# A change to a kernel

A Trainium2 kernel in raw Bass. Each change is traced through the code before it is run; then its result is given, and at the end why.

## The inputs

The reference program's inputs, by name, type and shape:

~~~text
x: float32 [8, 512, 512]
ctx_1024: float32 [8, 77, 512]
mask_Bx1xSxS2_ik1: int32 [8, 1, 512, 77]
L0_xattn_Wv: float32 [32, 32]
L0_xattn_Wk: float32 [32, 32]
L0_xattn_Wq: float32 [32, 32]
L0_xattn_Wo: float32 [512, 512]
L0_xattn_bo: float32 [512]
L0_ffn_w1: float32 [2048, 512]
L0_ffn_conv_w: float32 [2048, 1, 3]
L0_ffn_conv_b: float32 [2048]
L0_ffn_w2: float32 [512, 2048]
L1_xattn_Wq: float32 [1024, 512]
L1_xattn_bq: float32 [1024]
L1_xattn_Wk: float32 [1024, 512]
L1_xattn_bk: float32 [1024]
L1_xattn_Wv: float32 [1024, 512]
L1_xattn_bv: float32 [1024]
L1_xattn_Wo: float32 [512, 1024]
L1_ffn_moe_router: float32 [512, 8]
L1_ffn_moe_w13: float32 [8, 512, 2048]
L1_ffn_moe_w2: float32 [8, 1024, 512]
~~~

## The kernel

This version passes the check below. Parts that the changes do not touch are left out, as marked.

~~~python
from contextlib import ExitStack
import numpy as np
import concourse.bass as bass
from concourse import mybir
F32 = mybir.dt.float32
BF16 = mybir.dt.bfloat16
F16 = mybir.dt.float16
I32 = mybir.dt.int32
U32 = mybir.dt.uint32
ALU = mybir.AluOpType
ACT = mybir.ActivationFunctionType
AX = mybir.AxisListType
P = 128
B, S, D = 8, 512, 512
# ... lines 15 to 17 left out
NT = B * TPS
# ... lines 19 to 26 left out
class Chain:
    def __init__(self, engine, sem, base=0):
        self.engine, self.sem, self.base, self.n = engine, sem, base, 0
    def __call__(self, instruction):
        self.n += 1
        instruction.then_inc(self.sem, 1)
        self.engine.wait_ge(self.sem, self.base + self.n)
def at_least(engine, sem, value):
    if not (isinstance(value, int) and value <= 0):
        engine.wait_ge(sem, value)
# ... lines 37 to 48 left out
class Core:
    def __init__(self, nc, stack):
        sb = lambda name, shape, dt: stack.enter_context(nc.sbuf_tensor(name, shape, dt))
# ... lines 52 to 57 left out
        self.ident_bf = sb("ident_bf", [P, P], BF16)
def row_stats(nc, core, stats, rows, chain, t):
    chain(nc.vector.bn_stats(stats[:, :], rows))
    chain(nc.vector.tensor_copy(core.stats[:, t, :], stats[:, :]))
def norm_on_dve(nc, dve, core, chain, variance_ready, root_ready):
# ... lines 63 to 65 left out
    nc.vector.tensor_tensor(gap, st[:, :, 1], st[:, :, 4], ALU.subtract)
# ... lines 67 to 72 left out
    chain(nc.vector.reciprocal(core.rstd[:, :], root))
# ... lines 74 to 82 left out
def context(nc, core, x_in, w, bv_row, keys0, values0, keys1_out, values1_out):
    QUARTERS = 4
    per = NT // QUARTERS
    DH = 32
# ... lines 87 to 90 left out
    with ExitStack() as stack:
        sb = lambda name, shape, dt=F32: stack.enter_context(nc.sbuf_tensor("c_" + name, shape, dt))
        sem = stack.enter_context(Signals(nc, "c_"))
# ... lines 94 to 156 left out
        def _(pool):
            for a in (wv_bd, wkq_bd, core.ident, core.ident_bf):
# ... lines 159 to 163 left out
            for m in (core.ident, core.ident_bf):
# ... lines 165 to 213 left out
        def _(dve):
# ... lines 215 to 224 left out
            for u in range(in_layer0, len(products)):
                if u in after:
                    q = after[u]
                    dve.wait_ge(x_in_sb[q], 16)
                    with dve.Fori(0, per) as i:
                        t = i + q * per
                        row_stats(nc, core, stats, core.x[:, t, :], Chain(dve, steps, 2 * t), t)
                kind, n, i, lo, hi = products[u]
                src = bank[u % BANKS]
                if kind == "keys":
                    dve.wait_ge(product_copied, u + 1)
                    nc.vector.scalar_tensor_tensor(keys[1][:, 1, i, lo:hi], src[:, 0:hi - lo], bk[:, i:i + 1],
                                                   keys[1][:, 0, i, lo:hi], ALU.add, ALU.subtract
# ... lines 238 to 243 left out
def attention0(nc, core, keys, values, w):
    CH = 4
    ROWS_OF = 4
    DH = P // ROWS_OF
    SCALE = float(1.0 / np.sqrt(np.float32(D)))
    QUARTER = CH * KEYS
    with ExitStack() as stack:
        sb = lambda name, shape, dt=F32: stack.enter_context(nc.sbuf_tensor("a0_" + name, shape, dt))
        pb = lambda name, shape, dt=F32: stack.enter_context(nc.psum_tensor("a0_" + name, shape, dt))
        sem = lambda name: stack.enter_context(nc.semaphore("a0_" + name))
# ... lines 254 to 264 left out
        scores = [pb(f"scores{h}", [P, 2, 512]) for h in range(2)]
        ring = [pb(f"ring{i}", [P, 512]) for i in range(3)]
        out = pb("out", [P, 512])
# ... lines 268 to 273 left out
        out_ready = sem("out_ready"); out_added = sem("out_added"); stats_made = sem("stats_made")
# ... lines 275 to 298 left out
        def _(pool):
            pool.wait_ge(bo_in, 16)
            for t in range(NT):
                for half in range(2):
                    now = heads(e[:, t % 2, half, :])
                    pool.wait_ge(inverted, 2 * t + half + 1)
                    nc.gpsimd.tensor_tensor(now, now, total[:, t % 2, half, :].unsqueeze(2).broadcast_to(
# ... lines 306 to 309 left out
        def _(pe):
# ... lines 311 to 321 left out
            def score_half(t, half):
# ... lines 323 to 325 left out
                for c in range(CH):
                    for g in range(2):
                        rows = slice((2 * half + g) * DH, (2 * half + g + 1) * DH)
                        last = nc.tensor.matmul(scores[half][:, g, c * KEYS:(c + 1) * KEYS],
                                                xn_t[rows, t % 2, c, :], keys[rows, c, b * KEYS:(b + 1) * KEYS],
# ... lines 331 to 350 left out
            def output(t):
                pe.wait_ge(unit_copied, unit["mix", t] + 1)
                if t >= 1:
                    pe.wait_ge(out_added, t)
                for c in range(CH):
                    last = nc.tensor.matmul(out[:, :], mixed_t[:, t % 2, c, :], wo[:, c, :],
                                            start=(c == 0), stop=(c == CH - 1))
                last.then_inc(out_ready, 1)
            turn(0)
            for step in range(NT + 3):
# ... lines 361 to 370 left out
                if step >= 3:
                    output(step - 3)
# ... lines 373 to 376 left out
        def _(act):
# ... lines 378 to 403 left out
            def mixed(t):
                u = unit["mix", t]
                act.wait_ge(unit_ready, u + 1)
                if t >= 2:
                    act.wait_ge(out_ready, t - 1)
# ... lines 409 to 428 left out
        def _(dve):
            norm_on_dve(nc, dve, core, Chain(dve, steps), variance_ready, root_ready)
# ... lines 431 to 433 left out
            def shift(t, half):
# ... lines 435 to 441 left out
                nc.vector.tensor_tensor(grouped(now), raw, bias[:, t, :].unsqueeze(1).unsqueeze(1).broadcast_to(
                    [P, 2, CH, KEYS]), ALU.add).then_inc(biased, 1)
                dve.wait_ge(biased, 2 * t + half + 1)
                nc.vector.tensor_reduce(top[:, half, :], heads(now), AX.X, ALU.max).then_inc(topped, 1)
                dve.wait_ge(topped, 2 * t + half + 1)
                nc.vector.tensor_tensor(heads(now), heads(now), top[:, half, :].unsqueeze(2).broadcast_to(
                    [P, HALF, KEYS]), ALU.subtract).then_inc(shifted, 1)
            def invert(t, half):
# ... lines 450 to 453 left out
                nc.vector.tensor_reduce(sums, heads(e[:, t % 2, half, :]), AX.X, ALU.add).then_inc(summed, 1)
                dve.wait_ge(summed, 2 * t + half + 1)
                nc.vector.reciprocal(sums, sums).then_inc(inverted, 1)
            def add(t):
                dve.wait_ge(bo_added, t + 1)
                dve.wait_ge(out_ready, t + 1)
# ... lines 460 to 476 left out
def attention1(nc, core, plan, w):
    CH = 8
    HPC = H // CH
    DH = P // HPC
# ... lines 481 to 484 left out
    E = EXPERTS
# ... lines 486 to 491 left out
    with ExitStack() as stack:
        sb = lambda name, shape, dt=F32: stack.enter_context(nc.sbuf_tensor("a1_" + name, shape, dt))
        pb = lambda name, shape, dt=F32: stack.enter_context(nc.psum_tensor("a1_" + name, shape, dt))
        sem = lambda name: stack.enter_context(nc.semaphore("a1_" + name))
# ... lines 496 to 507 left out
        before = sb("before", [P, P], BF16)
# ... lines 509 to 512 left out
        slot_i = sb("slot_i", [P, SLOTS], I32)
        slot_f = sb("slot_f", [P, SLOTS])
# ... lines 515 to 522 left out
        rows = plan.rows_f
# ... lines 524 to 527 left out
        slot_e = sb("slot_e", [1, 2, SLOTS])
        first_f = plan.first
        jump = plan.jump
# ... lines 531 to 538 left out
        mixed_t = deep[1][:, 0:MC * D].rearrange("p (t a c n) -> p t a c n", t=2, a=2, c=CH)
        xn_t = deep[1][:, MC * D:2 * MC * D].rearrange("p (a k n) -> p a k n", a=2, k=KD)
        late = [deep[1][:, MC * D:2 * MC * D].rearrange("p (t a n) -> p t a n", t=SENT, a=2),
# ... lines 542 to 544 left out
        above_end = e[0:1, 0, :, :].rearrange("p h n -> p (h n)")[:, 0:SLOTS * (E - 1)].rearrange(
            "p (s x) -> p s x", x=E - 1)
        jumps = e[0:1, 1, :, :].rearrange("p h n -> p (h n)")[:, 0:SLOTS * (E - 1)].rearrange(
# ... lines 548 to 550 left out
        scores = [pb(f"scores{h}", [P, 2, 512]) for h in range(2)]
        ring = [pb(f"ring{i}", [P, 512]) for i in range(3)]
        out = pb("out", [P, 512])
# ... lines 554 to 563 left out
        out_ready = sem("out_ready"); out_added = sem("out_added"); stats_made = sem("stats_made")
# ... lines 565 to 659 left out
        def _(pool):
# ... lines 661 to 664 left out
            nc.gpsimd.iota(slot_i[:, :], pattern=[[1, SLOTS]], base=0, channel_multiplier=0).then_inc(constants, 1)
# ... lines 666 to 674 left out
            def split(t):
# ... lines 676 to 685 left out
                nc.gpsimd.tensor_tensor(row_of(t)[:, 1, :], xn[:, n % 2, :], row_of(t)[:, 0, :], ALU.subtract
                                        ).then_inc(sent_made, 1)
            def scatter(t):
                pool.wait_ge(sent_made, t + 1)
                for c in range(2):
                    pool.indirect_dma_start(
                        out=w["sorted_x"], out_offset=bass.IndirectOffsetOnAxis(ap=plan.rows[:, c, t:t + 1], axis=0),
                        in_=row_of(t).rearrange("p a d -> p (a d)"), in_offset=None
                    ).then_inc(late_out if t >= LATE else sent_out[t % SENT], 16)
            for step in range(STEPS):
                for half in range(2 if step < NT else 0):
                    now = heads(e[:, step % 2, half, :])
                    pool.wait_ge(inverted, 2 * step + half + 1)
                    nc.gpsimd.tensor_tensor(now, now, total[:, step % 2, half, :].unsqueeze(2).broadcast_to(
# ... lines 700 to 709 left out
                for n in chunks_at.get(step, ()):
                    parts = weight_parts(plan, 0, n)
                    pool.wait_ge(chunk_high, n + 1)
                    nc.gpsimd.tensor_tensor(parts[1], raw_chunk(n), parts[0], ALU.subtract).then_inc(chunk_low, 1)
# ... lines 714 to 717 left out
        def _(pe):
# ... lines 719 to 774 left out
            def score_half(t, half):
# ... lines 776 to 781 left out
                for cc in range(PER):
                    c = PER * half + cc
                    for a, d in PRODUCTS:
                        for g in range(HPC):
                            rows = slice(g * DH, (g + 1) * DH)
                            last = nc.tensor.matmul(scores[half][:, g, cc * KEYS:(cc + 1) * KEYS],
                                                    query[b % 2][rows, a, c, i * P:(i + 1) * P],
                                                    keys[rows, b % 2, d, c, :],
# ... lines 790 to 814 left out
            def output(t):
                pe.wait_ge(unit_low, low[unit["mix", t, 1]])
                if t >= 1:
                    pe.wait_ge(out_added, t)
                for c in range(CH):
                    for a, d in PRODUCTS:
                        last = nc.tensor.matmul(out[:, :], mixed_t[:, t % 2, a, c, :], wo[:, d, c, :],
                                                start=(c == 0 and a == d == 0),
                                                stop=(c == CH - 1 and (a, d) == PRODUCTS[-1]))
                last.then_inc(out_ready, 1)
# ... lines 825 to 829 left out
            for step in range(STEPS):
# ... lines 831 to 846 left out
                if 3 <= step < NT + 3:
                    output(step - 3)
# ... lines 849 to 858 left out
        def _(act):
# ... lines 860 to 921 left out
            def mixed(t, m):
                u = unit["mix", t, m]
                act.wait_ge(unit_ready, u + 1)
                if t >= 2 and m == 0:
                    act.wait_ge(out_ready, t - 1)
# ... lines 927 to 986 left out
            nc.scalar.activation(plan.weights[:, 1, :], gap[:, :], ACT.Exp).then_inc(ratio_made, 1)
            act.wait_ge(ratio_made, 1)
        @block.vector
        def _(dve):
            norm_on_dve(nc, dve, core, Chain(dve, steps), variance_ready, root_ready)
            def turned_rest(t):
# ... lines 993 to 995 left out
                rows = xn_t[:, :, :, i * P:(i + 1) * P]
                nc.vector.tensor_tensor(rows[:, 1, :, :], bank(u)[:, :].rearrange("p (k n) -> p k n", k=KD),
                                        rows[:, 0, :, :], ALU.subtract).then_inc(unit_low, 1)
            def projected_rest(b, c):
                u = unit["query", b, c]
                dve.wait_ge(unit_copied, copied[u])
                nc.vector.scalar_tensor_tensor(query[b % 2][:, 1, c, :], bank(u)[:, :], bq[:, c:c + 1],
                                               query[b % 2][:, 0, c, :], ALU.add, ALU.subtract
                                               ).then_inc(unit_low, 1)
            def mixed_rest(t, m):
# ... lines 1006 to 1008 left out
                nc.vector.tensor_tensor(parts[:, 1, :, :], bank(u)[:, :].rearrange("p (c n) -> p c n", c=PER),
                                        parts[:, 0, :, :], ALU.subtract).then_inc(unit_low, 1)
            def shift(t, half):
# ... lines 1012 to 1014 left out
                nc.vector.tensor_reduce(tops, raw, AX.X, ALU.max).then_inc(topped, 1)
# ... lines 1016 to 1018 left out
                nc.vector.tensor_tensor(grouped(e[:, t % 2, half, :]), raw,
                                        tops.unsqueeze(3).broadcast_to([P, 2, PER, KEYS]), ALU.subtract
                                        ).then_inc(shifted, 1)
            def invert(t, half):
# ... lines 1023 to 1026 left out
                nc.vector.tensor_reduce(sums, heads(e[:, t % 2, half, :]), AX.X, ALU.add).then_inc(summed, 1)
                dve.wait_ge(summed, 2 * t + half + 1)
                nc.vector.reciprocal(sums, sums).then_inc(inverted, 1)
            def add(t):
                dve.wait_ge(out_ready, t + 1)
# ... lines 1032 to 1034 left out
            routed = Chain(dve, route_steps)
            def moments(g):
# ... lines 1037 to 1041 left out
                nc.vector.tensor_tensor(distance, st[:, :, 1], st[:, :, 4], ALU.subtract)
# ... lines 1043 to 1047 left out
            def norms(g):
# ... lines 1049 to 1052 left out
                routed(nc.vector.reciprocal(rstd, root))
# ... lines 1054 to 1065 left out
            def choose(g):
                n = len(GROUPS[g])
                tiles = slice(GROUPS[g][0], GROUPS[g][-1] + 1)
                across = lambda a: a.unsqueeze(2).broadcast_to([P, n, E])
                orders = order[:, :].unsqueeze(1).broadcast_to([P, n, E])
                now, found = logits[:, 0:n, :], mark[:, 0:n, :]
                for c in range(2):
                    routed(nc.vector.tensor_reduce(best[:, c, tiles], now, AX.X, ALU.max))
                    routed(nc.vector.tensor_tensor(found, now, across(best[:, c, tiles]), ALU.is_equal))
                    routed(nc.vector.tensor_tensor(found, found, orders, ALU.mult))
                    routed(nc.vector.tensor_reduce(rank[:, 0:n], found, AX.X, ALU.max))
                    routed(nc.vector.tensor_tensor(chosen[:, c, 0:n, :], orders, across(rank[:, 0:n]), ALU.is_equal))
# ... lines 1078 to 1087 left out
            def rows_of(g):
# ... lines 1089 to 1100 left out
                for c in range(2):
                    routed(nc.vector.tensor_tensor(mark[:, 0:n, :], chosen[:, c, 0:n, :], run[:, 0:n, :], ALU.mult))
                    routed(nc.vector.tensor_reduce(rows[:, c, tiles], mark[:, 0:n, :], AX.X, ALU.add))
                nc.vector.tensor_copy(plan.rows[:, :, tiles], rows[:, :, tiles]).then_inc(rows_made, 1)
            def slots():
                nc.vector.tensor_tensor(gap[:, :], best[:, 1, :], best[:, 0, :], ALU.subtract).then_inc(gap_made, 1)
                dve.wait_ge(rows_made, len(GROUPS))
                routed(nc.vector.tensor_tensor(upto[:, :], upto[:, :], first_f[:, :], ALU.subtract))
                routed(nc.vector.tensor_scalar(slots_of[:, :], upto[:, :], P - 1.0, 1.0 / P, ALU.add, ALU.mult))
                routed(nc.vector.tensor_scalar(slots_of[:, :], slots_of[:, :], (P - 1.0) / (2 * P), MAGIC,
                                               ALU.subtract, ALU.add))
                routed(nc.vector.tensor_scalar(slots_of[:, :], slots_of[:, :], MAGIC, 1.0, ALU.subtract, ALU.max))
                nc.vector.tensor_scalar(jump[:, :], slots_of[:, :], -float(P), float(REGION), ALU.mult, ALU.add)
# ... lines 1114 to 1121 left out
                over = lambda a: a[0:1, 0:E - 1].unsqueeze(1).broadcast_to([1, SLOTS, E - 1])
                nc.vector.tensor_copy(plan.ends[:, :], ends[:, at, :])
                routed(nc.vector.tensor_tensor(above_end, slot_f[0:1, :].unsqueeze(2).broadcast_to([1, SLOTS, E - 1]),
                                               over(ends[:, at, :]), ALU.is_ge))
                routed(nc.vector.tensor_tensor(jumps, above_end, over(jump), ALU.mult))
                routed(nc.vector.tensor_reduce(slot_e[:, 0, :], above_end, AX.X, ALU.add))
                routed(nc.vector.tensor_reduce(slot_e[:, 1, :], jumps, AX.X, ALU.add))
                routed(nc.vector.scalar_tensor_tensor(slot_e[:, 1, :], slot_f[0:1, :], float(P), slot_e[:, 1, :],
                                                      ALU.mult, ALU.add))
                routed(nc.vector.tensor_copy(plan.expert[0:1, :], slot_e[:, 0, :]))
# ... lines 1132 to 1134 left out
            for k in range(KD):
                dve.wait_ge(weights_high, k + 1)
                nc.vector.tensor_tensor(wq[:, 1, k, :], raw_q[:, k, :], wq[:, 0, k, :], ALU.subtract
# ... lines 1138 to 1141 left out
            for c in range(CH):
                projected_rest(0, c)
                if c % 2:
                    dve.wait_ge(weights_high, KD + c // 2 + 1)
                    nc.vector.tensor_tensor(wo[:, 1, c - 1:c + 1, :], raw_o[:, c - 1:c + 1, :],
                                            wo[:, 0, c - 1:c + 1, :], ALU.subtract).then_inc(weights_low, 1)
            routed(nc.vector.tensor_reduce(sums[:, :], core.ident[:, :].rearrange("p (j m) -> p m j", m=SPREAD)[:, 0:E, :],
                                           AX.X, ALU.add))
# ... lines 1150 to 1184 left out
def ffn(nc, core, w, hidden, w1_in):
# ... lines 1186 to 1194 left out
    with ExitStack() as stack:
        sb = lambda name, shape, dt=F32: stack.enter_context(nc.sbuf_tensor("f_" + name, shape, dt))
        pb = lambda name, shape, dt=F32: stack.enter_context(nc.psum_tensor("f_" + name, shape, dt))
        sem = stack.enter_context(Signals(nc, "f_"))
# ... lines 1199 to 1232 left out
        product = [pb(f"product{i}", [P, 512]) for i in range(2)]
        out = [pb(f"out{i}", [P, 512]) for i in range(TPS)]
        front = pb("front", [P, 2, 512], F16)
        scales_bank = pb("scales_bank", [P, 512])
# ... lines 1237 to 1265 left out
        def _(sp):
# ... lines 1267 to 1272 left out
            for f in range(FILLS):
                sp.wait_ge(left_added, HC * f + 1)
                part = w["sorted_x"][f * blocks * P:(f + 1) * blocks * P, :]
                sp.dma_start(part.rearrange("(s p) d -> p s d", p=P),
                             zero_row[:, :].unsqueeze(1).broadcast_to([P, blocks, 2 * D])).then_inc(w["cleared"], 16)
# ... lines 1278 to 1305 left out
        def _(pe):
# ... lines 1307 to 1310 left out
            def flip(n, pair):
                pe.wait_ge(rounding, TPS * n + 2 * pair + 2)
                at_least(pe, front_copied, TPS // 2 * n + pair)
# ... lines 1314 to 1318 left out
            def scales_row(n):
                pe.wait_ge(wide_made, n + 1)
                at_least(pe, row2_copied, n - 1)
# ... lines 1322 to 1338 left out
            def first(b, j, parity):
                at_least(pe, scaled_down, HC * b + j - 1)
# ... lines 1341 to 1344 left out
            first(0, 0, 0)
            first(0, 1, 0)
            def iteration(b, parity, has_middle, has_back, has_front):
                done = b - 1
                def second(j):
                    if not has_back or j < 0:
                        return
                    if j == 0:
                        pe.wait_ge(columns_copied, 1)
                        at_least(pe, out_added, TPS * done)
                        for i in range(TPS):
                            nc.tensor.matmul(out[i][:, :], minus[:, :], w2_sums[:, :], start=True, stop=False)
                    pe.wait_ge(rounded, HC * done + j + 1)
# ... lines 1358 to 1362 left out
                for j in range(HC + LAG):
                    if has_middle and j + 2 < HC:
                        first(b, j + 2, parity)
                    elif has_front and HC <= j + 2 < HC + 2:
                        if j + 2 == HC:
                            pe.wait_ge(front_copied, TPS // 2 * (b + 2))
                        first(b, j + 2, 1 - parity)
# ... lines 1370 to 1374 left out
                if has_middle:
                    pe.wait_ge(tops_made, b + 1)
                    at_least(pe, row_copied, b + 1 + has_front)
# ... lines 1378 to 1388 left out
        def _(act):
            norm_on_act(nc, act, core, variance_ready, root_ready)
            def normed(n, i):
                t = TPS * n + i
                at_least(act, front_ready, TPS // 2 * n)
# ... lines 1394 to 1399 left out
            def copy_row(n, parity):
                act.wait_ge(row_ready, n + 1)
                at_least(act, scaled_down, HC * (n - 1))
                nc.scalar.activation(down_row[:, parity, :], scales_bank[:, :], ACT.Copy, scale=mean[:, 0:1]
                                     ).then_inc(row_copied, 1)
            def copy_front(n, pair, parity):
                at_least(act, product_ready, HC * (n - 1))
# ... lines 1407 to 1425 left out
            def taps(b, j):
                act.wait_ge(scaled_down, HC * b + j + 1)
                at_least(act, hidden_made, HC * b + j + 1 - BUF)
# ... lines 1429 to 1433 left out
            def iteration(b, parity, has_middle, has_back, has_front):
                done = b - 1
                def silu(j):
                    act.wait_ge(right_added, HC * b + j + 1)
                    if has_back:
                        act.wait_ge(hq_used, HC * done + j + 1)
                    nc.scalar.activation(hidden[:, j, :], y[:, j % BUF, :], ACT.Silu).then_inc(hidden_made, 1)
                def round_up(j):
                    if has_back:
                        act.wait_ge(scaled_up, HC * done + j + 1)
# ... lines 1444 to 1467 left out
                if has_middle:
                    act.wait_ge(row2_ready, b + 1)
                    at_least(act, scaled_up, HC * b)
# ... lines 1471 to 1473 left out
        def _(dve):
            norm_on_dve(nc, dve, core, Chain(dve, steps), variance_ready, root_ready)
            chain = Chain(dve, steps, NORM_STEPS)
            def ternary(i, arrived, weights):
                flat = weights[:, :, :].rearrange("p c n -> p (c n)")
                dve.wait_ge(arrived, 16)
                nc.vector.tensor_reduce(sums[:, i:i + 1], raw[i], AX.X, ALU.add, apply_absolute_value=True
# ... lines 1481 to 1484 left out
                chain(nc.vector.reciprocal(inv_mean[:, i:i + 1], mean[:, i:i + 1]))
                chain(nc.vector.tensor_scalar(raw[i], raw[i], inv_mean[:, i:i + 1], MAGIC, ALU.mult, ALU.add))
                chain(nc.vector.tensor_scalar(raw[i], raw[i], MAGIC, 1.0, ALU.subtract, ALU.min))
                nc.vector.tensor_scalar(flat, raw[i], -1.0, None, ALU.max).then_inc(weights_made, 1)
            def scales(n):
                norm = Chain(dve, norm_steps, 3 * n)
                dve.wait_ge(xn_made, TPS * (n + 1))
                at_least(dve, wide_made, n)
                at_least(dve, rounding, TPS * n)
                norm(nc.vector.tensor_reduce(top[:, :], xn[:, :, :], AX.X, ALU.max, apply_absolute_value=True))
                norm(nc.vector.tensor_scalar(top[:, :], top[:, :], SMALLEST, None, ALU.max))
                norm(nc.vector.reciprocal(up[:, :], top[:, :]))
                nc.vector.tensor_scalar(up[:, :], up[:, :], FULL, None, ALU.mult).then_inc(up_made, 1)
                at_least(dve, row2_ready, n - 1)
                nc.vector.tensor_scalar(wide[:, :, :], top[:, :].unsqueeze(2).broadcast_to([P, TPS, P]),
# ... lines 1500 to 1504 left out
            def scale_down(b, j, parity):
                dve.wait_ge(product_ready, HC * b + j + 1)
                at_least(dve, taps_made, HC * b + j + 1 - BUF)
                at_least(dve, left_added, HC * b + j + 1 - BUF)
# ... lines 1509 to 1513 left out
            def iteration(b, parity, has_middle, has_back, has_front):
                done = b - 1
                def largest(g):
                    lo, hi = GROUPS[g]
                    chain = Chain(dve, group_steps, (2 * len(GROUPS) - 2) * b + max(2 * g - 1, 0))
                    at_least(dve, tops_flipped, b)
                    dve.wait_ge(hidden_made, HC * b + hi)
                    result = chain if g < len(GROUPS) - 1 else (lambda last: last.then_inc(tops_made, 1))
                    chain(nc.vector.tensor_reduce(tops[:, min(g, 1), :],
                                                  hidden[:, lo:hi, :].rearrange("p c n -> p n c"), AX.X, ALU.max,
# ... lines 1524 to 1541 left out
                    if has_front and j == 3:
                        scales(b + 1)
                if has_middle:
                    largest(len(GROUPS) - 2)
                    largest(len(GROUPS) - 1)
                def add(i):
                    if not has_back:
                        return
                    t = TPS * done + i
                    nc.vector.scalar_tensor_tensor(core.x[:, t, :], out[i][:, :], down2[:, i:i + 1],
                                                   core.x[:, t, :], ALU.mult, ALU.add).then_inc(out_added, 1)
                    dve.wait_ge(out_added, t + 1)
                    nc.vector.bn_stats(core.stats[:, t, :], core.x[:, t, :]).then_inc(stats_made, 1)
                if has_back:
                    dve.wait_ge(hq_used, HC * b)
                add(0)
                if has_middle:
                    small = Chain(dve, top_steps, 5 * b)
                    dve.wait_ge(tops_flipped, b + 1)
                    at_least(dve, row_ready, b + 1 + has_front)
                    small(nc.vector.tensor_reduce(top2[:, :], scales_bank[:, :].rearrange("p (i n) -> p i n", i=TPS),
                                                  AX.X, ALU.max))
                    small(nc.vector.tensor_scalar(top2[:, :], top2[:, :], SMALLEST, None, ALU.max))
                    small(nc.vector.reciprocal(up2[:, :], top2[:, :]))
                    small(nc.vector.tensor_scalar(up2[:, :], up2[:, :], FULL, None, ALU.mult))
                    nc.vector.tensor_copy(wide[:, :, :], up2[:, :].unsqueeze(2).broadcast_to([P, TPS, P])
                                          ).then_inc(wide2_made, 1)
                for i in range(1, TPS):
                    add(i)
                if has_middle:
                    small(nc.vector.tensor_scalar(down2[:, :], top2[:, :], mean[:, 1:2], 1.0 / FULL,
                                                  ALU.mult, ALU.mult))
            iterations(dve, iteration)
            dve.wait_ge(stats_made, NT)
PRODUCTS = ((0, 0), (0, 1), (1, 0))
EXPERTS = 8
MID = 1024
MC = MID // P
CW = 1024
CHUNKS = (KD * 2 * MID + MC * D) // CW
PER13 = KD * 2 * MID // CW
SLOTS = (2 * B * S) // P + EXPERTS - 1
REGION = B * S
FILLS = 8
ROWS = EXPERTS * REGION + 1024
class Plan:
    def __init__(self, nc, stack):
        sb = lambda name, shape, dt: stack.enter_context(nc.sbuf_tensor(name, shape, dt))
        self.weights13 = sb("weights13", [P, 2, 2, KD, 2 * MID], BF16)
        self.weights2 = sb("weights2", [P, 2, 2, MC, D], BF16)
        self.raw = sb("raw_weights", [P, 2, CW], F32)
        self.rows = sb("plan_rows", [P, 2, NT], U32)
        self.weights = sb("plan_weights", [P, 2, NT], F32)
        self.ends = sb("plan_ends", [P, EXPERTS], I32)
        self.expert = sb("plan_expert", [1, SLOTS], I32)
        self.base = sb("plan_base", [1, SLOTS], I32)
        self.y_rows = sb("plan_y_rows", [P, 2, NT], U32)
        self.rows_f = sb("plan_rows_f", [P, 2, NT], F32)
        self.first = sb("plan_first", [P, EXPERTS], F32)
        self.jump = sb("plan_jump", [P, EXPERTS], F32)
def weight_rows(w13, w2, x, c):
    if c < PER13:
        k, col = divmod(c * CW, 2 * MID)
        return w13[x, k * P:(k + 1) * P, col:col + CW]
    k = (c - PER13) * CW // D
    n = CW // D
    return w2[x, k * P:(k + n) * P, :].rearrange("(k p) n -> p k n", p=P)
def weight_parts(plan, x, c):
    if c < PER13:
        k, col = divmod(c * CW, 2 * MID)
        return [plan.weights13[:, x % 2, part, k, col:col + CW] for part in range(2)]
    k = (c - PER13) * CW // D
    n = CW // D
    return [plan.weights2[:, x % 2, part, k:k + n, :].rearrange("p k n -> p (k n)") for part in range(2)]
def experts(nc, core, plan, w, sorted_x, sorted_y):
    with ExitStack() as stack:
        sb = lambda name, shape, dt=F32: stack.enter_context(nc.sbuf_tensor("e_" + name, shape, dt))
        pb = lambda name, shape, dt=F32: stack.enter_context(nc.psum_tensor("e_" + name, shape, dt))
        sem = lambda name: stack.enter_context(nc.semaphore("e_" + name))
        x_t = sb("x_t", [P, 2, 2, KD, P], BF16)
# ... lines 1622 to 1635 stand in the diff
        x_in = [sem(f"x_in{i}") for i in range(2)]
# ... lines 1637 to 1643 stand in the diff
        def slots(engine, slot):
            slot(0, 0, True, False)
            slot(1, 1, False, False)
            with engine.Fori(1, PAIRS - 1) as pair:
                slot(2 * pair, 0, False, False)
                slot(2 * pair + 1, 1, False, False)
            slot(SLOTS - 3, 0, False, False)
            slot(SLOTS - 2, 1, False, False)
            slot(SLOTS - 1, 0, False, True)
        @block.gpsimd
        def _(pool):
            nc.gpsimd.memset(token[:, :], 0.0).then_inc(place_free, 1)
            pool.wait_ge(place_free, 1)
            told = [0]
            def announce():
                at_least(pool, experts_in, told[0])
                nc.gpsimd.tensor_tensor(token[:, 1:2], token[:, 0:1], token[:, 0:1], ALU.mult
                                        ).then_inc(experts_in, 1)
                told[0] += 1
            announce()
            later = [(x, c) for x in range(EXPERTS) for c in range(0 if x else PER13, CHUNKS)]
            def load(n):
                raw = plan.raw[:, n % 2, :]
                if later[n][1] >= PER13:
                    raw = raw.rearrange("p (k n) -> p k n", n=D)
                pool.dma_start(raw, weight_rows(w["w13"], w["w2"], *later[n])).then_inc(raw_in[n % 2], 16)
            load(0)
            load(1)
            for n, (x, c) in enumerate(later):
                if c == 0 and x >= 2:
                    end = pool.value_load(plan.ends[0:1, x - 2:x - 1], min_val=1, max_val=SLOTS)
                    pool.wait_ge(out_ready, end)
                    nc.gpsimd.tensor_tensor(token[:, 2:3], token[:, 0:1], token[:, 0:1], ALU.mult
                                            ).then_inc(place_free, 1)
                    pool.wait_ge(place_free, x)
                parts = weight_parts(plan, x, c)
                pool.wait_ge(raw_in[n % 2], 16 * (n // 2 + 1))
                nc.gpsimd.tensor_copy(parts[0], plan.raw[:, n % 2, :]).then_inc(split, 1)
                pool.wait_ge(split, 2 * n + 1)
                nc.gpsimd.tensor_tensor(parts[1], plan.raw[:, n % 2, :], parts[0], ALU.subtract
                                        ).then_inc(split, 1)
                pool.wait_ge(split, 2 * n + 2)
                if n + 2 < len(later):
                    load(n + 2)
                if c in (PER13 - 1, CHUNKS - 1):
                    announce()
        @block.sync
        def _(sp):
            def x_rows_of(s):
                base = sp.value_load(plan.base[0:1, bass.ds(s, 1)], min_val=0, max_val=ROWS - P)
                return sorted_x[bass.ds(base, P), :]
            def x_load(s, u):
                sp.dma_start_transpose(out=x_t[:, u, :, :, :].rearrange("p a k n -> p (a k) n"), in_=x_rows_of(s)
# ... lines 1697 to 1709 stand in the diff
        def _(pe):
            def half_products(s, u, half, expert):
                at_least(pe, mid_made, 2 * s + half - 1)
                for part in range(2):
                    col = part * MID + half * 512
                    for k in range(KD):
                        for a, b in PRODUCTS:
                            last = nc.tensor.matmul(gate_up[half][:, part, :], x_t[:, u, a, k, :],
                                                    plan.weights13[:, bass.ds(expert % 2, 1), b, k, col:col + 512],
# ... lines 1719 to 1739 stand in the diff
            def expert_of(s):
                return pe.value_load(plan.expert[0:1, bass.ds(s, 1)], min_val=0, max_val=EXPERTS - 1)
            def slot(s, u, first, last):
                expert = expert_of(s)
# ... lines 1744 to 1819 stand in the diff
        sb = lambda name, shape, dt=F32: stack.enter_context(nc.sbuf_tensor("o_" + name, shape, dt))
        sem = lambda name: stack.enter_context(nc.semaphore("o_" + name))
        y = sb("y", [P, BUFFERS, 2, D])
        gathered = [sem(f"gathered{i}") for i in range(BUFFERS)]
        first_added = sem("first_added"); added = sem("added"); stored = sem("stored")
        block = stack.enter_context(nc.Block("combine"))
        @block.gpsimd
        def _(pool):
            for t in range(NT):
                if t >= BUFFERS:
                    pool.wait_ge(added, t - BUFFERS + 1)
                for c in range(2):
                    pool.indirect_dma_start(
                        out=y[:, t % BUFFERS, c, :], out_offset=None, in_=sorted_y,
                        in_offset=bass.IndirectOffsetOnAxis(ap=plan.y_rows[:, c, t:t + 1], axis=0)
                    ).then_inc(gathered[t % BUFFERS], 16)
        @block.vector
        def _(dve):
            for t in range(NT):
                dve.wait_ge(gathered[t % BUFFERS], 32 * (t // BUFFERS + 1))
                nc.vector.scalar_tensor_tensor(core.x[:, t, :], y[:, t % BUFFERS, 0, :], plan.weights[:, 0, t:t + 1],
                                               core.x[:, t, :], ALU.mult, ALU.add).then_inc(first_added, 1)
                dve.wait_ge(first_added, t + 1)
                nc.vector.scalar_tensor_tensor(core.x[:, t, :], y[:, t % BUFFERS, 1, :], plan.weights[:, 1, t:t + 1],
                                               core.x[:, t, :], ALU.mult, ALU.add).then_inc(added, 1)
        @block.sync
        def _(sp):
            for t in range(NT):
                sp.wait_ge(added, t + 1)
                sp.dma_start(out[t * P:(t + 1) * P, :], core.x[:, t, :]).then_inc(stored, 16)
            sp.wait_ge(stored, 16 * NT)
def column(a, t):
    return a[:, bass.ds(t, 1)]
def program(nc, t):
    with ExitStack() as stack:
        core = Core(nc, stack)
        scratch = lambda name, shape, dt=F32: nc.dram_tensor(name, shape, dt).ap()
        keys1 = scratch("keys1", [2, 2 * D, BK], BF16)
        values1 = scratch("values1", [B, KEYS, 2 * D])
        sorted_x = scratch("sorted_x", [ROWS, 2 * D], BF16)
        sorted_y = scratch("sorted_y", [SLOTS * P, D])
        cleared = stack.enter_context(nc.semaphore("cleared"))
        with ExitStack() as both:
            hidden = both.enter_context(nc.sbuf_tensor("hidden", [P, 4 * KD, S], F32))
            w1_in = both.enter_context(nc.semaphore("w1_in"))
            ahead = (hidden[:, :, :].rearrange("p c n -> p (c n)").rearrange("p (k n) -> p k n", k=KD),
                     t["w1_t"].rearrange("(k p) n -> p k n", p=P), w1_in)
            with ExitStack() as first:
                keys0 = first.enter_context(nc.sbuf_tensor("keys0", [P, KD, BK], F32))
                values0 = first.enter_context(nc.sbuf_tensor("values0", [KEYS, B, D], F32))
                bv_row = hidden[:, 0:2, :].rearrange("p c n -> p (c n)")
                context(nc, core, t["x"], t, bv_row, keys0, values0, keys1, values1)
                attention0(nc, core, keys0, values0, dict(mask=t["mask"], wo_t=t["wo0_t"], bo=t["bo0"], ahead=ahead))
            ffn(nc, core, dict(t, sorted_x=sorted_x, cleared=cleared), hidden, w1_in)
        plan = Plan(nc, stack)
        attention1(nc, core, plan, dict(keys=keys1, values=values1, wq_t=t["wq1_t"], wo_t=t["wo1_t"], bq=t["bq1"],
                                        router=t["router"], sorted_x=sorted_x, cleared=cleared, w13=t["w13"],
                                        w2=t["w2"]))
        experts(nc, core, plan, t, sorted_x, sorted_y)
        combine(nc, core, plan, sorted_y, t["out"])
def layouts(i):
    c = np.ascontiguousarray
    a = {k: np.asarray(v) for k, v in i.items()}
    ctx = a["ctx_1024"]
    chunks = lambda v: c(v.reshape(-1, P).T)
    return {
        "x": c(a["x"].reshape(B * S, D)),
        "ctx_t": c(ctx.reshape(BK, D).T),
        "mask": c(a["mask_Bx1xSxS2_ik1"].reshape(B, S, KEYS)),
        "wk0": c(a["L0_xattn_Wk"]), "wq0": c(a["L0_xattn_Wq"]), "wv0_t": c(a["L0_xattn_Wv"].T),
        "wo0_t": c(a["L0_xattn_Wo"].T), "bo0": c(a["L0_xattn_bo"]),
        "wk1_t": c(a["L1_xattn_Wk"].T), "wq1_t": c(a["L1_xattn_Wq"].T), "wv1_t": c(a["L1_xattn_Wv"].T),
        "wo1_t": c(a["L1_xattn_Wo"].T),
        "bq1": chunks(a["L1_xattn_bq"]), "bk1": chunks(a["L1_xattn_bk"]), "bv1": c(a["L1_xattn_bv"]),
        "w1_t": c(a["L0_ffn_w1"].T), "w2_t": c(a["L0_ffn_w2"].T),
        "conv_w": c(a["L0_ffn_conv_w"].reshape(-1, P, 3).transpose(1, 0, 2)),
        "conv_b": chunks(a["L0_ffn_conv_b"]),
        "router": c(a["L1_ffn_moe_router"]), "w13": c(a["L1_ffn_moe_w13"]), "w2": c(a["L1_ffn_moe_w2"]),
    }
def kernel(**inputs):
# ... lines 1900 to 1907 left out
    done = run_bass_kernel_spmd(nc, [{"in_" + name: a for name, a in arrays.items()}], core_ids=[0])
    return np.asarray(done.results[0]["out"]).reshape(B, S, D)
~~~

## The check

Each version is built for the chip and then run in the instruction-level simulator with its race detector on. The run must end, and the outputs must be finite and agree with the reference within bounds. A version can fail by a data race, a semaphore race, a deadlock, NaN or inf, wrong values, a read of memory that it has not written, or a refusal by the build. The simulator fills memory that was never written with NaN and refuses most reads of bytes that still belong to an earlier tile. The race detector takes semaphore waits and drains, with what follows from them, as order. Queue order serves between TensorE's matmuls and transposes, except in the row-tile case below; on another engine it does not order a compute instruction's write after an earlier compute instruction's read, whatever the distance. It also counts as data races, when nothing orders them, two engines on one PSUM bank and 32-partition quadrant, reads included; two matmuls from different row tiles of one tiling mode into one bank and quadrant; and two Pool instructions in which different Q7 cores both read or both write the same 16 partitions, the cores being counted from each operand's start partition. A wait on an engine's compute instruction covers its earlier compute instructions. Most reads of SBUF or PSUM bytes last written under another tensor's name are refused, padding included.

## Change 1, to the kernel above

~~~diff
--- before.py
+++ after.py
@@ -1622,14 +1622,13 @@
         gate = sb("gate", [P, 2, 512])
         mid = sb("mid", [P, 2, 512])
         mid_parts = sb("mid_parts", [P, 2, 2, 512], BF16)
-        mid_t = sb("mid_t", [P, 2, MC, P], BF16)
+        mid_t = sb("mid_t", [P, 2, 2, 2, MC // 2, P], BF16)
         y_rows = sb("y_rows", [P, 2, D])
         token = sb("token", [1, 3])
         beyond = sb("beyond", [P, 2 * NT, EXPERTS - 1])
         skipped = sb("skipped", [P, 2 * NT])
         denominator = sb("denominator", [P, NT])
         gate_up = [pb(f"gate_up{h}", [P, 2, 512]) for h in range(2)]
-        mid_flip = [pb(f"mid_flip{h}", [P, 2 * MC // 2 * P], BF16) for h in range(2)]
         out = pb("out", [P, 512])
         raw_in = [sem(f"raw_in{i}") for i in range(2)]
         split = sem("split"); mid_high = sem("mid_high"); mid_low = sem("mid_low")
@@ -1637,7 +1636,7 @@
         y_out = [sem(f"y_out{i}") for i in range(2)]
         place_free = sem("place_free"); experts_in = sem("experts_in")
         halves_ready = sem("halves_ready"); gate_made = sem("gate_made"); mid_made = sem("mid_made")
-        mid_flipped = sem("mid_flipped"); mid_copied = sem("mid_copied")
+        mid_turned = [[sem(f"mid_turned{half}{u}") for u in range(2)] for half in range(2)]
         out_ready = sem("out_ready"); out_copied = sem("out_copied"); plan_steps = sem("plan_steps")
         block = stack.enter_context(nc.Block("experts"))
         PAIRS = SLOTS // 2
@@ -1697,13 +1696,26 @@
                                        ).then_inc(x_in[u], 16)
             for s in range(2):
                 x_load(s, s)
+            def mid_turn(s, u, half):
+                sp.dma_start_transpose(out=mid_t[:, u, half, :, :, :].rearrange("p a j n -> p (a j) n"),
+                                       in_=mid_parts[:, half, :, :].rearrange("p a n -> p (a n)")
+                                       ).then_inc(mid_turned[half][u], 16)
+            def y_store(s, u):
+                sp.dma_start(sorted_y[bass.ds(s * P, P), :], y_rows[:, u, :]).then_inc(y_out[u], 16)
             def slot(s, u, first, last):
                 if not isinstance(s, int) or s + 2 < SLOTS:
                     sp.wait_ge(halves_ready, 2 * s + 2)
                     x_load(s + 2, u)
-                sp.wait_ge(out_copied, s + 1)
-                sp.dma_start(sorted_y[bass.ds(s * P, P), :], y_rows[:, u, :]).then_inc(y_out[u], 16)
+                if first:
+                    sp.wait_ge(mid_low, 2)
+                else:
+                    sp.wait_ge(out_copied, s)
+                    y_store(s - 1, 1 - u)
+                mid_turn(s, u, 0)
+                mid_turn(s, u, 1)
             slots(sp, slot)
+            sp.wait_ge(out_copied, SLOTS)
+            y_store(SLOTS - 1, (SLOTS - 1) % 2)
             for u in range(2):
                 sp.wait_ge(y_out[u], 16 * (PAIRS + 1 - u))
         @block.tensor
@@ -1719,21 +1731,14 @@
                                                     start=(k == 0 and a == b == 0),
                                                     stop=(k == KD - 1 and a == 1))
                 last.then_inc(halves_ready, 1)
-            def flip_mid(s, half):
-                pe.wait_ge(mid_low, 2 * s + half + 1)
-                at_least(pe, mid_copied, 2 * s + half - 1)
-                for j in range(MC):
-                    last = nc.tensor.transpose(mid_flip[half][:, j * P:(j + 1) * P],
-                                               mid_parts[:, half, j // 4, j % 4 * P:(j % 4 + 1) * P],
-                                               core.ident_bf[:, :])
-                last.then_inc(mid_flipped, 1)
-            def output(s, expert):
+            def output(s, u, expert):
                 pe.wait_ge(experts_in, 2 * expert + 2)
-                pe.wait_ge(mid_copied, 2 * s + 2)
+                for half in range(2):
+                    pe.wait_ge(mid_turned[half][u], 16 * (s // 2 + 1))
                 at_least(pe, out_copied, s)
                 for j in range(MC):
                     for a, b in PRODUCTS:
-                        last = nc.tensor.matmul(out[:, :], mid_t[:, a, j, :],
+                        last = nc.tensor.matmul(out[:, :], mid_t[:, u, j // (MC // 2), a, j % (MC // 2), :],
                                                 plan.weights2[:, bass.ds(expert % 2, 1), b, j, :],
                                                 start=(j == 0 and a == b == 0), stop=(j == MC - 1 and a == 1))
                 last.then_inc(out_ready, 1)
@@ -1744,76 +1749,50 @@
                 pe.wait_ge(experts_in, 2 * expert + 1)
                 pe.wait_ge(x_in[u], 16 * (s // 2 + 1))
                 half_products(s, u, 0, expert)
-                if not first:
-                    flip_mid(s - 1, 1)
                 half_products(s, u, 1, expert)
                 if not first:
-                    output(s - 1, expert_of(s - 1))
-                flip_mid(s, 0)
+                    output(s - 1, 1 - u, expert_of(s - 1))
             slots(pe, slot)
-            flip_mid(SLOTS - 1, 1)
-            output(SLOTS - 1, expert_of(SLOTS - 1))
+            output(SLOTS - 1, (SLOTS - 1) % 2, expert_of(SLOTS - 1))
         @block.scalar
         def _(act):
             def gates(s, half):
                 act.wait_ge(halves_ready, 2 * s + half + 1)
                 at_least(act, mid_made, 2 * s + half - 1)
                 nc.scalar.activation(gate[:, half, :], gate_up[half][:, 0, :], ACT.Silu).then_inc(gate_made, 1)
-            def out_copy(s, u):
+            def out_copy(s, u, last):
                 act.wait_ge(out_ready, s + 1)
                 if not isinstance(s, int) or s >= 2:
                     act.wait_ge(y_out[u], 16 * (s // 2))
+                if not last:
+                    act.wait_ge(mid_low, 2 * s + 4)
                 nc.scalar.activation(y_rows[:, u, :], out[:, :], ACT.Copy).then_inc(out_copied, 1)
             def slot(s, u, first, last):
                 gates(s, 0)
                 gates(s, 1)
                 if not first:
-                    out_copy(s - 1, 1 - u)
+                    out_copy(s - 1, 1 - u, False)
             slots(act, slot)
-            out_copy(SLOTS - 1, (SLOTS - 1) % 2)
+            out_copy(SLOTS - 1, (SLOTS - 1) % 2, True)
         @block.vector
         def _(dve):
-            def multiply(s, half):
+            def multiply(s, u, half):
                 n = 2 * s + half
                 dve.wait_ge(gate_made, n + 1)
                 at_least(dve, mid_low, n - 1)
                 nc.vector.tensor_tensor(mid[:, half, :], gate[:, half, :], gate_up[half][:, 1, :], ALU.mult
                                         ).then_inc(mid_made, 1)
                 dve.wait_ge(mid_made, n + 1)
-                at_least(dve, mid_flipped, n - 1)
+                if not isinstance(s, int) or s >= 1:
+                    dve.wait_ge(mid_turned[half][1 - u], 16 * ((s + 1) // 2))
                 nc.vector.tensor_copy(mid_parts[:, half, 0, :], mid[:, half, :]).then_inc(mid_high, 1)
                 dve.wait_ge(mid_high, n + 1)
                 nc.vector.tensor_tensor(mid_parts[:, half, 1, :], mid[:, half, :], mid_parts[:, half, 0, :],
                                         ALU.subtract).then_inc(mid_low, 1)
-            def mid_copy(s, half):
-                dve.wait_ge(mid_flipped, 2 * s + half + 1)
-                if half == 0:
-                    at_least(dve, out_ready, s)
-                nc.vector.tensor_copy(mid_t[:, :, half * MC // 2:(half + 1) * MC // 2, :],
-                                      mid_flip[half][:, :].rearrange("p (a j n) -> p a j n", a=2, j=MC // 2)
-                                      ).then_inc(mid_copied, 1)
             def slot(s, u, first, last):
-                multiply(s, 0)
-                if not first:
-                    mid_copy(s - 1, 1)
-                multiply(s, 1)
-                mid_copy(s, 0)
-            done = Chain(dve, plan_steps)
-            rows = plan.rows_f[:, :, :].rearrange("p c t -> p (c t)")
-            across = lambda a: a.unsqueeze(1).broadcast_to([P, 2 * NT, EXPERTS - 1])
-            done(nc.vector.tensor_tensor(beyond[:, :, :], rows.unsqueeze(2).broadcast_to([P, 2 * NT, EXPERTS - 1]),
-                                         across(plan.first[:, 1:EXPERTS]), ALU.is_ge))
-            done(nc.vector.tensor_tensor(beyond[:, :, :], beyond[:, :, :], across(plan.jump[:, 0:EXPERTS - 1]),
-                                         ALU.mult))
-            done(nc.vector.tensor_reduce(skipped[:, :], beyond[:, :, :], AX.X, ALU.add))
-            done(nc.vector.tensor_tensor(plan.y_rows[:, :, :].rearrange("p c t -> p (c t)"), rows, skipped[:, :],
-                                         ALU.subtract))
-            done(nc.vector.tensor_scalar(denominator[:, :], plan.weights[:, 1, :], 1.0, None, ALU.add))
-            done(nc.vector.reciprocal(plan.weights[:, 0, :], denominator[:, :]))
-            done(nc.vector.tensor_tensor(plan.weights[:, 1, :], plan.weights[:, 1, :], plan.weights[:, 0, :],
-                                         ALU.mult))
+                multiply(s, u, 0)
+                multiply(s, u, 1)
             slots(dve, slot)
-            mid_copy(SLOTS - 1, 1)
 def combine(nc, core, plan, sorted_y, out):
     BUFFERS = 4
     with ExitStack() as stack:
~~~

### Trace

1. Hunks in order.
   - H1: `mid_t` goes from [P,2,MC,P] to [P,2,2,2,MC//2,P]. The two PSUM tensors `mid_flip` go away.
   - H2: semaphores `mid_flipped` and `mid_copied` are replaced by four `mid_turned[half][u]`.
   - H3 (SP): `mid_turn` and `y_store` are added. The store of slot s moves to SP's slot s+1, and a tail store is added.
   - H4 (PE): `flip_mid` is removed. `output` takes u, waits on `mid_turned` and indexes the new `mid_t`.
   - H5: the `flip_mid` calls in the PE slot are removed. ACT's `out_copy` gains a wait on `mid_low`. DVE's `multiply` waits on `mid_turned`, and `mid_copy` is removed. The whole `done = Chain(dve, plan_steps)` block that writes `plan.y_rows` and `plan.weights` is also removed.

2. Space. `mid_t` was 2·8·128·2 = 4096 bytes per partition and is now 2·2·2·4·128·2 = 8192. The printed large tensors at this point are weights13 64 KiB, weights2 32, raw 8, x_t 4, gate 4, mid 4, mid_parts 4, mid_t 8 and y_rows 4, and `beyond` is about 1.8. `core.x` holds NT = 32 tiles of 512 fp32, 64 KiB. The sum is near 198 KiB plus small items, against about 208 usable. Part of Core is left out, so the total is not exact. PSUM only shrinks.

3. Is the transposing DMA legal and correctly laid out? The source `mid_parts[:, half]` is [128, 1024] bf16 in SBUF, and the destination is [128, 8, 128] in SBUF. It is 2-byte, issued from SP and has 128 partitions, which meets the constraints in the Trainium skill's DMA page. Column a·512 + j·128 + n goes to block a·4 + j, that is `mid_t[:, u, half, a, j, :]`. `output` reads `j // 4, a, j % 4`, so channel half·512 + j'·128 meets `weights2` row block j. The form matches `x_load` (1024 columns to 8 blocks). All transposes here are issued from SP, one stream, so the corruption between two streams does not arise.

4. Does SP issue `mid_turn` after its source is complete? At slot 0, `sp.wait_ge(mid_low, 2)` covers both halves. At slot 1, `out_copied >= 1` comes from `out_copy(0)`, which waited `mid_low >= 4`. In a middle trip s=10, `out_copied >= 10` comes from `out_copy(9)`, which waited 2·9+4 = 22 = 2·10+2. At s=70, `out_copy(69)` waits 142, all 71 pairs. The order holds through ACT.

5. Is the source overwritten too early? `multiply(s, u, half)` waits `mid_turned[half][1-u] >= 16*((s+1)//2)`. For s=1, `[half][0] >= 16` means turn(0). For s=2, `[half][1] >= 16` means turn(1). For s=3, `[half][0] >= 32` means turn(2). For s=70, `[half][1] >= 560` means the 35th odd turn, slot 69. The full multiple of 16 is waited on, so the reads are finished.

6. Is `mid_t[u]` overwritten while PE reads it? turn(s) follows `out_copied >= s`, hence `out_ready >= s`, hence output(s-1) and output(s-2) are complete. The new data are read after `mid_turned[half][u] >= 16*(s//2+1)`: s=0 gives 16, s=1 gives 16, s=2 gives 32, s=70 gives 576 = 36·16. Slots 0, 2, ..., 70 are 36 turns, so the count is met.

7. Could two DMAs in flight share one `mid_turned`? turn(s) follows output(s-2), which waited for turn(s-2) on the same semaphore. DVE's wait in multiply(s) concerns turn(s-1). The next increment of that semaphore is turn(s+1), behind `mid_low >= 2s+4`, so behind multiply(s+1). No foreign increment can meet the wait.

8. Is there a cycle?
   - Slot 0: PE does products 0, ACT gates 0, DVE multiplies 0, then SP turns 0.
   - Slot 1: PE does products 1 (needing `mid_made` 1 and 2) and then output(0), which needs turn(0). ACT gates slot 1, and `out_copy(0)` needs `out_ready` 1 and `mid_low` 4. multiply(1) needs gates(1) and turn(0), neither of which depends on `out_copy(0)`. SP slot 1 then stores y(0) and turns 1.
   - Slot 10: `out_copy(9)` needs `y_out[1] >= 64`, the stores of slots 1, 3, 5 and 7. y_store(7) is issued in SP slot 8, ahead of turn(9).
   - Tail: output(70) needs turn(70), and `out_copy(70)` has last=True and skips the `mid_low` wait. SP waits `out_copied >= 71` and stores.

   `y_out` reaches 576 and 560, as its final waits ask. The chain advances.

9. PSUM and reuse. `gate_up[half]` has ACT on one 2 KiB bank and DVE on the other, while PE rewrites after `mid_made >= 2s+half-1`, which is multiply(s-1, half). `out` is rewritten after `out_copied >= s`. `mid` is rewritten after `mid_low >= n-1`. `y_rows[:, u]` is rewritten after the `y_out` wait. x_t is reloaded after `halves_ready >= 2s+2`. Every pair closes.

10. The waits removed with `mid_copy` and `flip_mid` guarded only `mid_flip` and the old single `mid_t`. Those uses are gone or replaced in steps 5 and 6.

11. Who now writes what the removed `done` block wrote? It held `done(nc.vector.tensor_tensor(plan.y_rows[:, :, :].rearrange("p c t -> p (c t)"), rows, skipped[:, :], ...))`, `reciprocal(plan.weights[:, 0, :], ...)` and the multiply that normalises `plan.weights[:, 1, :]`. No added line contains any of them. After `slot`, DVE goes straight to `slots(dve, slot)`. The allocations `beyond`, `skipped` and `denominator` stay, unused. In the printed lines `attention1` writes `plan.rows`, `plan.rows_f` through `rows`, and `plan.weights[:, 1, :]`, but never `plan.y_rows` or `plan.weights[:, 0, :]`.

12. Who reads them? `combine` begins with `pool.indirect_dma_start(... in_offset=bass.IndirectOffsetOnAxis(ap=plan.y_rows[:, c, t:t + 1], axis=0))` at t=0, c=0. `plan.y_rows` is a uint32 tensor of its own name, so its bytes are unwritten. They hold the fill pattern, which read as an index lies far beyond the SLOTS·128 = 9088 rows of `sorted_y`. Either the unwritten read is refused or the gather leaves its bounds. After that, DVE would multiply by the unwritten `plan.weights[:, 0, t:t+1]`.

13. Weighing. The transposing pipeline in `experts` holds by steps 3 to 9, so the run should reach `combine`. There the first gather uses offsets that nothing wrote, on every schedule. The read of the unwritten weight would come later, as would wrong values from the un-normalised second weight. The forecast is a failure by an unwritten read or out-of-bounds access. The left-out lines are the only reservation.

Verdict before the run: it reads memory that it has not written, or goes out of bounds (chance of passing: 3 in 100).

### Result

The version read memory that it had not written, or went out of bounds.

~~~text
RuntimeError: Attempt to read data for sbuf tensor plan_y_rows (id: 74) accessed memory that's potentially conflicting with
  - f_xn (line 1196, 
~~~

## Trying a fix

Steps 11 and 12 found this. `plan_y_rows` (id 74) in the message is the tensor they name; `f_xn`, to which the cut line 1196 belongs, is the earlier tensor whose bytes it reuses. The deleted `done` chain has to return, before `slots(dve, slot)`.

~~~diff
--- before.py
+++ after.py
@@ -1793,4 +1793,18 @@
                 multiply(s, u, 0)
                 multiply(s, u, 1)
+            done = Chain(dve, plan_steps)
+            rows = plan.rows_f[:, :, :].rearrange("p c t -> p (c t)")
+            across = lambda a: a.unsqueeze(1).broadcast_to([P, 2 * NT, EXPERTS - 1])
+            done(nc.vector.tensor_tensor(beyond[:, :, :], rows.unsqueeze(2).broadcast_to([P, 2 * NT, EXPERTS - 1]),
+                                         across(plan.first[:, 1:EXPERTS]), ALU.is_ge))
+            done(nc.vector.tensor_tensor(beyond[:, :, :], beyond[:, :, :], across(plan.jump[:, 0:EXPERTS - 1]),
+                                         ALU.mult))
+            done(nc.vector.tensor_reduce(skipped[:, :], beyond[:, :, :], AX.X, ALU.add))
+            done(nc.vector.tensor_tensor(plan.y_rows[:, :, :].rearrange("p c t -> p (c t)"), rows, skipped[:, :],
+                                         ALU.subtract))
+            done(nc.vector.tensor_scalar(denominator[:, :], plan.weights[:, 1, :], 1.0, None, ALU.add))
+            done(nc.vector.reciprocal(plan.weights[:, 0, :], denominator[:, :]))
+            done(nc.vector.tensor_tensor(plan.weights[:, 1, :], plan.weights[:, 1, :], plan.weights[:, 0, :],
+                                         ALU.mult))
             slots(dve, slot)
 def combine(nc, core, plan, sorted_y, out):
~~~

The chain writes `plan.y_rows` and both halves of `plan.weights` before `combine` reads them. Its seven increments go to `plan_steps` alone, and its three scratch tensors are already allocated, so neither space nor another count changes. DVE only starts its slots later. What remains is a wrong value from the transposing pipeline that the refused read could have hidden; steps 3 to 9 hold against that. Chance of passing: 90 in 100.

The patched version passed the check.

The run confirms that the missing chain was the only fault the check meets; the patched version was not run on a chip. The patch cures it, since the offsets and both weight columns are computed again. The new transposing pipeline stays whole. Only the deletion of the chain is given up, and the three scratch tensors it uses are no longer idle. The weight columns were not tested apart from the offsets.

## Why change 1 failed

The rule that decides comes from the check's text: most reads of SBUF or PSUM bytes last written under another tensor's name are refused. Before the change, the chain's subtract wrote the offsets on DVE ahead of DVE's own slots, and so before `combine`. `Plan` is allocated after `ffn` has returned its space, so its tensors can lie on bytes that `ffn` wrote.

A chip would be harmed too (not run). The code leaves no producer for the offsets, so the gathers would take rows by leftover data, and `combine` would scale them by an unwritten column 0 and an un-normalised column 1.

The trace in hindsight. The forecast was right. Steps 11 and 12 decided it: the removed block is listed by what it wrote, and its reader is found in `combine`.

Step 12 is false in "They hold the fill pattern": the message shows that the bytes were last written under an earlier tensor's name. The later read of `plan.weights[:, 0, t:t+1]` that steps 12 and 13 expect was not reached, so what that column's bytes hold is not shown.

Step 10 is false in "guarded only": in `flip_mid`, `pe.wait_ge(mid_low, 2 * s + half + 1)` guarded the read of `mid_parts`. Step 4 covers what replaces that wait, so the verdict is untouched.

Step 2's total rests partly on left-out lines of `Core`. The result settles the doubt about space, since the build went through. The patched version keeps the new transposing pipeline, which bears out the conclusions of steps 3 to 9 in the simulator.

To carry over. When a pipeline rewrite removes a block beside the code it replaces, list every tensor that block wrote and look for readers in later functions, here `plan.y_rows` and `plan.weights` in `combine`. Unwritten bytes of a late allocation may hold an earlier tensor's data, not a fill value.
